# A change to a kernel

A Trainium2 kernel in Tile for eight cores. Each change is traced through the code before it is run; then its result is given, and at the end why.

## The inputs

From the reference program:

~~~python
kernel_name = 'mk_sandwich_d1_jaxref_r4_0c3b91'
_drawn_inputs = setup_float32
def setup_float32(seed: int=0):
    np.random.seed(seed)
    _w = jnp.asarray
    def _L0_attn_setup():
        import jax, jax.numpy as jnp
        import numpy as np
        D_MODEL = 256
        H = 16
        DH = D_MODEL // H
        WIN = 7
        PAD = WIN // 2
        B, L = (2, 1024)
        key = jax.random.key(0)
        ks = jax.random.split(key, 12)
        s = lambda k, shape: jax.random.normal(k, shape, dtype=jnp.float32) * 0.02
        return {'x': jax.random.normal(ks[0], (B, L, D_MODEL), dtype=jnp.float32), 'wq': s(ks[1], (D_MODEL, D_MODEL)), 'wk': s(ks[2], (D_MODEL, D_MODEL)), 'wv': s(ks[3], (D_MODEL, D_MODEL)), 'wo': s(ks[4], (D_MODEL, D_MODEL)), 'bo': s(ks[5], (D_MODEL,)), 'cw1': s(ks[6], (H, 32, 1)), 'cb1': s(ks[7], (H, 32)), 'cw2': s(ks[8], (H, 32, 32)), 'cb2': s(ks[9], (H, 32)), 'cw3': s(ks[10], (H, 1, 32)), 'cb3': s(ks[11], (H, 1))}
    _L0_attn_in = _L0_attn_setup()
    def _L0_ffn_setup():
        import jax, jax.numpy as jnp
        import numpy as np
        B, T, D, H, E = (4, 512, 256, 512, 8)
        TOP_K = int(E * 0.25)
        key = jax.random.key(0)
        ks = jax.random.split(key, 6)
        x = jax.random.normal(ks[0], (B, T, D), dtype=jnp.float32)
        gate = jax.random.normal(ks[1], (D, E), dtype=jnp.float32)
        W1 = jax.random.normal(ks[2], (E, D, H), dtype=jnp.float32) * D ** (-0.5)
        b1 = jnp.zeros((E, H), dtype=jnp.float32)
        W2 = jax.random.normal(ks[3], (E, H, D), dtype=jnp.float32) * H ** (-0.5)
        b2 = jnp.zeros((E, D), dtype=jnp.float32)
        return {'x': x, 'gate': gate, 'W1': W1, 'b1': b1, 'W2': W2, 'b2': b2}
    _L0_ffn_in = _L0_ffn_setup()
    _d = {'L0_attn_x': _L0_attn_in['x'], 'L0_attn_wq': _L0_attn_in['wq'], 'L0_attn_wk': _L0_attn_in['wk'], 'L0_attn_wv': _L0_attn_in['wv'], 'L0_attn_wo': _L0_attn_in['wo'], 'L0_attn_bo': _L0_attn_in['bo'], 'L0_attn_cw1': _L0_attn_in['cw1'], 'L0_attn_cb1': _L0_attn_in['cb1'], 'L0_attn_cw2': _L0_attn_in['cw2'], 'L0_attn_cb2': _L0_attn_in['cb2'], 'L0_attn_cw3': _L0_attn_in['cw3'], 'L0_attn_cb3': _L0_attn_in['cb3'], 'L0_ffn_gate': _L0_ffn_in['gate'], 'L0_ffn_W1': _L0_ffn_in['W1'], 'L0_ffn_b1': _L0_ffn_in['b1'], 'L0_ffn_W2': _L0_ffn_in['W2'], 'L0_ffn_b2': _L0_ffn_in['b2']}
    _x0 = _d['L0_attn_x']
    _d['L0_attn_x'] = jax.random.normal(jax.random.fold_in(jax.random.key(0), 1), (4, 1024, 256), dtype=_x0.dtype)
    del _x0
    return _d
def setup_float32(seed=0):
    import zlib
    import numpy as np
    out = dict(_drawn_inputs(seed))
    spreads = {'L0_ffn_b1': (0.0, 0.1), 'L0_ffn_b2': (0.0, 0.1)}
    factors = {'L0_attn_cw1': 26.175,
     'L0_attn_cb1': 64.0,
     'L0_attn_cw2': 21.86,
     'L0_attn_cb2': 53.43,
     'L0_attn_cw3': 23.31,
     'L0_attn_cb3': 8.0}
    for name, (base, spread) in spreads.items():
        noise = np.random.default_rng([zlib.crc32(name.encode()), seed]).standard_normal(out[name].shape)
        drawn = base * np.exp(spread * noise) if base else spread * noise
        out[name] = jnp.asarray(drawn.astype(out[name].dtype))
    for name, factor in factors.items():
        out[name] = (out[name] * factor).astype(out[name].dtype)
    return out
def setup_inputs():
    return {k: jnp.asarray(v).astype(jnp.bfloat16) for k, v in setup_float32(0).items()}
~~~

## The kernel

This version passes the check below.

~~~python
import numpy as np
import ml_dtypes
import concourse.bass as bass
import concourse.tile as tile
from concourse import mybir
from concourse.libnrt import PhysicalAddress, get_dma_mask_from_physical, logical_to_physical_core_id
F32 = mybir.dt.float32
BF16 = mybir.dt.bfloat16
F16 = mybir.dt.float16
ALU = mybir.AluOpType
ACT = mybir.ActivationFunctionType
AX = mybir.AxisListType
W = 7
TOK = 512
HT = 256
KW = HT + 6
D = 256
E = 8
HID = 512
DSC = 1024.0
def input_shard_spec():
    return {}
def _consts():
    r = np.arange(112)
    rw, rh = r // 16, r % 16
    sel = np.zeros((112, W, 2, 128), np.float32)
    for w in range(W):
        for c in range(2):
            for ch in range(128):
                sel[w * 16 + c * 8 + ch // 16, w, c, ch] = 1.0
    sel = sel.reshape(112, W * 2 * 128)
    same = DSC * (rh[:, None] == rh[None, :]).astype(np.float32)
    wmask = (rw[:, None] == np.arange(W)[None, :]).astype(np.float32)
    rep = (np.arange(16)[:, None] == rh[None, :]).astype(np.float32)
    bones = (np.arange(128)[:, None] // 16 == np.arange(8)[None, :]).astype(np.float32)
    ident = np.eye(128, dtype=np.float32)
    halo = np.ones((8, 12), np.float32)
    for r_ in range(8):
        halo[r_, 0:3] = r_ % 2
        halo[r_, 9:12] = 1 - r_ % 2
    pos = np.broadcast_to(np.linspace(0, 1, W, dtype=np.float32)[None], (128, W))
    parts = (("pos", pos), ("wmask", wmask), ("rep", rep), ("same", same), ("same_eps", same * 1e-9))
    cf = np.zeros((128, sum(a.shape[1] for _, a in parts)), np.float32)
    o = {}
    k = 0
    for nm, a in parts:
        cf[: a.shape[0], k : k + a.shape[1]] = a
        o[nm] = (k, a.shape[1])
        k += a.shape[1]
    return sel, np.concatenate([ident, bones], 1), cf, o, halo
def kernel(tc, ins, outs):
    nc = tc.nc
    out = outs[0]
    x, wq, wk, wv, wo, bo = (ins["L0_attn_" + n] for n in ("x", "wq", "wk", "wv", "wo", "bo"))
    cw1, cb1, cw2, cb2, cw3, cb3 = (ins["L0_attn_" + n] for n in ("cw1", "cb1", "cw2", "cb2", "cw3", "cb3"))
    gate, W1, b1, W2, b2 = (ins["L0_ffn_" + n] for n in ("gate", "W1", "b1", "W2", "b2"))
    xf = x.rearrange("b l d -> (b l) d")
    of = out.rearrange("b l d -> (b l) d")
    sel_np, idb_np, cf_np, cfo, halo_np = _consts()
    sel_d = nc.inline_tensor(sel_np.astype(np.float16), name="c_sel")
    idb_d = nc.inline_tensor(idb_np.astype(ml_dtypes.bfloat16), name="c_idb")
    cf_d = nc.inline_tensor(cf_np, name="c_cf")
    halo_d = nc.inline_tensor(halo_np, name="c_halo")
    pid = nc.sync.partition_id()
    from contextlib import ExitStack
    with ExitStack() as ctx:
        cst = ctx.enter_context(tc.tile_pool(name="cst", bufs=1))
        wrk = ctx.enter_context(tc.tile_pool(name="wrk", bufs=2))
        ps = ctx.enter_context(tc.tile_pool(name="ps", bufs=2, space=bass.MemoryType.PSUM))
        pacc = ctx.enter_context(tc.tile_pool(name="pacc", bufs=1, space=bass.MemoryType.PSUM))
        ms = ExitStack()
        ms.enter_context(tc.manual_schedule())
        nc.scalar.preload_act_table_set("natural_log_exp_and_others")
        idb = cst.tile([128, 136], BF16, name="idb")
        nc.scalar.dma_start(idb[:], idb_d[:, :])
        wn = [cst.tile([128, 2, D], BF16, name=f"wn{i}") for i in range(4)]
        for i, w_ in ((1, wk), (0, wq)):
            nc.scalar.dma_start(wn[i][:], w_.rearrange("(m p) i -> p m i", p=128))
        cft = cst.tile([128, cf_np.shape[1]], F32, name="cft")
        nc.scalar.dma_start(cft[:], cf_d[:, :])
        x_h = [cst.tile([128, 2, D], BF16, name=f"x_{h}") for h in range(2)]
        xh = cst.tile([12, D], BF16, name="xh")
        hstart = (pid // 2) * 1024 + 512 - (pid % 2) * 3
        nc.sync.dma_start(x_h[0][:], xf[bass.ds(pid * TOK, HT), :].rearrange("(t p) d -> p t d", p=128))
        nc.sync.dma_start(xh[3:9, :], xf[bass.ds(pid * TOK + HT - 3, 6), :])
        nc.sync.dma_start(xh[0:3, :], xf[bass.ds(hstart, 3), :])
        nc.sync.dma_start(xh[9:12, :], xf[bass.ds(hstart, 3), :])
        hm = cst.tile([12, 1], F32, name="hm")
        nc.sync.dma_start(hm[:], halo_d[bass.ds(pid, 1), :].rearrange("a b -> b a"))
        def cf(nm, p=128):
            k, n = cfo[nm]
            return cft[0:p, k : k + n]
        nc.sync.dma_start(x_h[1][:], xf[bass.ds(pid * TOK + HT, HT), :].rearrange("(t p) d -> p t d", p=128))
        nc.sync.dma_start(wn[2][:], wv.rearrange("(m p) i -> p m i", p=128))
        nc.sync.dma_start(wn[3][:], wo.rearrange("(m p) i -> p m i", p=128))
        sel = cst.tile([112, W * 2, 128], F16, name="sel")
        nc.sync.dma_start(sel[:], sel_d[:, :].rearrange("p (a b) -> p a b", b=128))
        gate_sb = cst.tile([128, 2, E], BF16, name="gate_sb")
        nc.sync.dma_start(gate_sb[:], gate.rearrange("(k p) e -> p k e", p=128))
        b1b = cst.tile([32, 128], BF16, name="b1b")
        nc.sync.dma_start(b1b[:], b1.rearrange("e (m p) -> (e m) p", p=128))
        b2_sb = cst.tile([8, D], BF16, name="b2_sb")
        nc.sync.dma_start(b2_sb[:], b2[:, :])
        w1s = [cst.tile([128, 2, HID], BF16, name=f"w1_{e}") for e in range(E)]
        w2s = [cst.tile([128, 4, D], BF16, name=f"w2_{e}") for e in range(E)]
        for e in range(E):
            nc.sync.dma_start(w1s[e][:], W1[e].rearrange("(k p) h -> p k h", p=128))
            nc.sync.dma_start(w2s[e][:], W2[e].rearrange("(k p) d -> p k d", p=128))
        bd = cst.tile([128, 4, 4, 32], BF16, name="bd")
        nc.gpsimd.memset(bd[:], 0.0)
        w3 = cst.tile([128, 64], BF16, name="w3")
        nc.gpsimd.memset(w3[:], 0.0)
        cw2b = cst.tile([128, 4, 32], BF16, name="cw2b")
        nc.gpsimd.dma_start(cw2b[:], cw2.rearrange("(g a) j i -> (a j) g i", g=4))
        cv = cst.tile([16, 128], BF16, name="cv")
        nc.gpsimd.dma_start(cv[0:4, :], cw1.rearrange("(g a) i o -> g (a i o)", g=4))
        nc.gpsimd.dma_start(cv[4:8, :], cb1.rearrange("(g a) i -> g (a i)", g=4))
        nc.gpsimd.dma_start(cv[8:12, :], cb2.rearrange("(g a) i -> g (a i)", g=4))
        nc.gpsimd.dma_start(cv[12:16, :], cw3.rearrange("(g a) o i -> g (a o i)", g=4))
        cb3b = cst.tile([16, 1], BF16, name="cb3b")
        with nc.allow_non_contiguous_dma("tiny conn bias"):
            nc.gpsimd.dma_start(cb3b[:], cb3[:, :])
        bo_sb = cst.tile([1, D], BF16, name="bo_sb")
        nc.gpsimd.dma_start(bo_sb[:], bo.rearrange("(a d) -> a d", a=1))
        c16 = cst.tile([128, 136], F16, name="c16")
        id16 = c16[:, 0:128]
        bones = c16[:, 128:136]
        idf = cst.tile([128, 128], F32, name="idf")
        identf = idf[:]
        dum = cst.tile([128, 512], F16, name="dum")
        nc.vector.memset(dum[:], 0.0)
        ones = cst.tile([1, 128], F16, name="ones")
        nc.vector.memset(ones[:], 1.0)
        onec = cst.tile([128, 1], BF16, name="onec")
        nc.vector.memset(onec[:], 1.0)
        epst = cst.tile([128, 1], F32, name="epst")
        nc.vector.memset(epst[:], 1e-5)
        nc.vector.tensor_copy(c16[:], idb[:])
        def warm(n, cols, tag="y"):
            pool = pacc if tag in ("y", "s") else ps
            d_ = pool.tile([128, 512], F32, name="dmy", tag=tag)
            for _ in range(n):
                nc.tensor.matmul(d_[:, 0:cols], dum[:, 0:128], dum[:, 0:cols], start=True, stop=True)
        def rstd_of(var, n, nm):
            l = wrk.tile([128, n], F32, name="ln_" + nm, tag=f"ln_t{n}", bufs=3)
            nc.scalar.activation(l[:], var, ACT.Ln, bias=epst[:])
            r = wrk.tile([128, n], F32, name="rs_" + nm, tag=f"rs_t{n}", bufs=4)
            nc.scalar.activation(r[:], l[:], ACT.Exp, scale=-0.5)
            return r
        st = cst.tile([128, 5, 6], F32, name="st")
        mvA = cst.tile([128, 3, 2], F32, name="mvA")
        mvB = cst.tile([128, 2, 2], F32, name="mvB")
        nc.vector.memset(mvA[:, 2, :], 1.0)
        xnT = [cst.tile([128, 2, KW], F16, name=f"xnT{h}") for h in range(2)]
        xn = [cst.tile([128, 2, D], F16, name=f"xn{h}") for h in range(2)]
        xnh = cst.tile([12, D], F16, name="xnh")
        mn = cst.tile([128, 4], F32, name="mn")
        nb = cst.tile([128, 2], F32, name="nb")
        def ln1A():
            for t in range(2):
                nc.vector.bn_stats(st[:, t], x_h[0][:, t])
            nc.vector.bn_aggr(mvA[:, 0], st[:, 0])
            nc.vector.bn_stats(st[0:12, 4], xh[:])
            nc.vector.bn_aggr(mvA[:, 1], st[:, 1])
            nc.vector.bn_aggr(mvA[0:12, 2], st[0:12, 4])
            rs = rstd_of(mvA[:, :, 1], 3, "l10")
            nc.gpsimd.tensor_scalar(mn[:, 0:2], mvA[:, 0:2, 0], -1.0, None, ALU.mult)
            yield
            for t in range(2):
                nc.vector.tensor_scalar(xn[0][:, t], x_h[0][:, t], mvA[:, t, 0:1], rs[:, t : t + 1], ALU.subtract, ALU.mult)
            nc.vector.tensor_tensor(rs[0:12, 2:3], rs[0:12, 2:3], hm[:], ALU.mult)
            nc.vector.tensor_scalar(xnh[:], xh[:], mvA[0:12, 2, 0:1], rs[0:12, 2:3], ALU.subtract, ALU.mult)
            yield
            px = [ps.tile([128, HT], F16, name="px", tag=("f1", "f2")[k]) for k in range(2)]
            pxh = ps.tile([128, 2, 16], F16, name="pxh", tag="e")
            for t in range(2):
                for k in range(2):
                    nc.tensor.transpose(px[k][:, t * 128 : (t + 1) * 128], xn[0][:, t, k * 128 : (k + 1) * 128], id16)
            for k in range(2):
                nc.tensor.transpose(pxh[:, k, 0:12], xnh[:, k * 128 : (k + 1) * 128], id16[0:12, 0:12])
            nc.vector.tensor_copy(xnT[0][:, 0, 3 : 3 + HT], px[0][:])
            nc.scalar.copy(xnT[0][:, 1, 3 : 3 + HT], px[1][:])
            nc.vector.tensor_copy(xnT[0][:, :, 0:3], pxh[:, :, 0:3])
            nc.vector.tensor_copy(xnT[0][:, :, 3 + HT :], pxh[:, :, 6:9])
            nc.vector.tensor_copy(xnT[1][:, :, 0:3], pxh[:, :, 3:6])
            nc.vector.tensor_copy(xnT[1][:, :, 3 + HT :], pxh[:, :, 9:12])
            yield
        def ln1B():
            for t in range(2):
                nc.vector.bn_stats(st[:, 2 + t], x_h[1][:, t])
            for t in range(2):
                nc.vector.bn_aggr(mvB[:, t], st[:, 2 + t])
            nc.gpsimd.tensor_scalar(mn[:, 2:4], mvB[:, :, 0], -1.0, None, ALU.mult)
            yield
            rs = rstd_of(mvB[:, :, 1], 2, "l11")
            nc.gpsimd.tensor_tensor(nb[:], mn[:, 2:4], rs[:], ALU.mult)
            yield
            for t in range(2):
                nc.scalar.activation(xn[1][:, t], x_h[1][:, t], ACT.Identity, scale=rs[:, t : t + 1], bias=nb[:, t : t + 1])
                yield
            px = ps.tile([128, 2, HT], F16, name="px", tag="f1")
            for t in range(2):
                for k in range(2):
                    nc.tensor.transpose(px[:, k, t * 128 : (t + 1) * 128], xn[1][:, t, k * 128 : (k + 1) * 128], id16)
            nc.scalar.copy(xnT[1][:, :, 3 : 3 + HT], px[:])
            yield
        wT = cst.tile([128, 3, 2, D], BF16, name="wT")
        woT = cst.tile([128, 2, D], F16, name="woT")
        def wtrans(i):
            pt = ps.tile([128, 2, D], BF16, name="pt", tag="f2")
            for m in range(2):
                for k in range(2):
                    nc.tensor.transpose(pt[:, k, m * 128 : (m + 1) * 128], wn[i][:, m, k * 128 : (k + 1) * 128], idb[:, 0:128])
            return pt
        qT = [cst.tile([128, 2, HT], F16, name=f"qT{h}") for h in range(2)]
        kT = [cst.tile([128, 2, KW], F16, name=f"kT{h}") for h in range(2)]
        kT1 = [cst.tile([128, 2, KW], F16, name=f"kT1{h}") for h in range(2)]
        vT = [cst.tile([128, 2, KW], F16, name=f"vT{h}") for h in range(2)]
        vT1 = [cst.tile([128, 2, KW], F16, name=f"vT1{h}") for h in range(2)]
        def qkv(h):
            def kv(i, dst, dst1):
                for m in range(2):
                    pk = ps.tile([128, KW], F32, name="pk", tag="f1" if h or m == 0 else "f2")
                    for k in range(2):
                        nc.tensor.matmul(pk[:], wT[:, i, k, m * 128 : (m + 1) * 128], xnT[h][:, k], start=(k == 0), stop=(k == 1))
                    if m or h or i == 2:
                        nc.scalar.copy(dst[:, m], pk[:])
                    else:
                        nc.vector.tensor_copy(dst[:, m], pk[:])
                nc.gpsimd.tensor_copy(dst1[:, :, 0 : KW - 1], dst[:, :, 1:KW])
            kv(1, kT[h], kT1[h])
            yield
            pq = ps.tile([128, 2, HT], F32, name="pq", tag="f1" if h else "e")
            for m in range(2):
                for k in range(2):
                    nc.tensor.matmul(pq[:, m], wT[:, 0, k, m * 128 : (m + 1) * 128], xnT[h][:, k, 3 : 3 + HT], start=(k == 0), stop=(k == 1))
            nc.scalar.copy(qT[h][:], pq[:])
            yield
            kv(2, vT[h], vT1[h])
            yield
        cn = {}
        lnc = cst.tile([112, 1], F32, name="lnc")
        Dm = cst.tile([112, 112], F16, name="Dm")
        def conn():
            pcv = ps.tile([128, 16], BF16, name="pcv", tag="f1")
            nc.tensor.transpose(pcv[:], cv[:], idb[0:16, 0:16])
            cvT = cst.tile([128, 4, 4], F32, name="cvT")
            nc.vector.tensor_copy(cvT[:], pcv[:].rearrange("p (a b) -> p a b", a=4))
            for a in range(4):
                nc.gpsimd.tensor_copy(bd[32 * a : 32 * a + 32, :, a, :], cw2b[32 * a : 32 * a + 32])
            h1 = cst.tile([128, 4, W], F32, name="h1")
            nc.gpsimd.tensor_tensor(h1[:], cvT[:, 0].unsqueeze(2).to_broadcast([128, 4, W]), cf("pos").unsqueeze(1).to_broadcast([128, 4, W]), ALU.mult)
            nc.gpsimd.tensor_tensor(h1[:], h1[:], cvT[:, 1].unsqueeze(2).to_broadcast([128, 4, W]), ALU.add)
            for a in range(4):
                nc.gpsimd.tensor_copy(w3[32 * a : 32 * a + 32, a::20], cvT[32 * a : 32 * a + 32, 3])
            cb3f = cst.tile([16, 1], F32, name="cb3f")
            nc.gpsimd.tensor_copy(cb3f[:], cb3b[:])
            yield
            pbd = ps.tile([128, 4, 128], BF16, name="pbd", tag="e")
            for g in range(4):
                nc.tensor.transpose(pbd[:, g], bd[:, g].rearrange("p a b -> p (a b)"), idb[:, 0:128])
            h1b = cst.tile([128, 4, W], F16, name="h1b")
            nc.scalar.activation(h1b[:], h1[:], ACT.Gelu)
            yield
            bdT = cst.tile([128, 4, 128], BF16, name="bdT")
            nc.scalar.copy(bdT[:], pbd[:])
            yield
            ph = ps.tile([128, 4, W], F32, name="ph", tag="f1")
            for g in range(4):
                nc.tensor.matmul(ph[:, g], bdT[:, g], h1b[:, g], start=True, stop=True)
            h2 = cst.tile([128, 4, W], F32, name="h2")
            nc.vector.tensor_tensor(h2[:], ph[:], cvT[:, 2].unsqueeze(2).to_broadcast([128, 4, W]), ALU.add)
            h2b = cst.tile([128, 4, W], F16, name="h2b")
            nc.scalar.activation(h2b[:], h2[:], ACT.Gelu)
            nc.scalar.preload_act_table_set("natural_log_exp_and_others")
            yield
            pc = ps.tile([16, W], F32, name="pc", tag="f1")
            for g in range(4):
                nc.tensor.matmul(pc[:], w3[:, g * 16 : g * 16 + 16], h2b[:, g], start=(g == 0), stop=(g == 3))
            cc = cst.tile([16, W], F32, name="cc")
            nc.vector.tensor_scalar(cc[:], pc[:], cb3f[:], None, ALU.add)
            cm = cst.tile([16, 1], F32, name="cm")
            nc.vector.tensor_reduce(cm[:], cc[:], AX.X, ALU.max, negate=True)
            ce = cst.tile([16, W], F32, name="ce")
            cs = cst.tile([16, 1], F32, name="cs")
            nc.scalar.activation(ce[:], cc[:], ACT.Exp, bias=cm[:], accum_out=cs[:])
            cl = cst.tile([16, 1], F32, name="cl")
            nc.scalar.activation(cl[:], cs[:], ACT.Ln)
            yield
            lc = cst.tile([16, W], F32, name="lc")
            nc.vector.tensor_scalar(lc[:], cc[:], cm[:], cl[:], ALU.add, ALU.subtract)
            yield
            pcr = ps.tile([112, W], F32, name="pcr", tag="f1")
            nc.tensor.matmul(pcr[:], cf("rep", 16), lc[:], start=True, stop=True)
            cm7 = cst.tile([112, W], F32, name="cm7")
            nc.vector.tensor_tensor(cm7[:], pcr[:], cf("wmask", 112), ALU.mult)
            yield
            nc.vector.reduce_sum(lnc[:], cm7[:], axis=AX.X)
            cve = cst.tile([112, 1], F32, name="cve")
            nc.scalar.activation(cve[:], lnc[:], ACT.Exp)
            yield
            nc.vector.scalar_tensor_tensor(Dm[:], cf("same", 112), cve[:], cf("same_eps", 112), ALU.mult, ALU.add)
            yield
        b1T = cst.tile([128, 32], F32, name="b1T")
        boc = cst.tile([1, 2, D], F16, name="boc")
        def wo_prep():
            pws = ps.tile([128, 2], F32, name="pws", tag="f1")
            for k in range(2):
                for m in range(2):
                    nc.tensor.matmul(pws[:, k : k + 1], wn[3][:, m, k * 128 : (k + 1) * 128], onec[:], start=(m == 0), stop=(m == 1))
            pt = wtrans(3)
            bs = cst.tile([1, 1], F32, name="bs")
            nc.vector.reduce_sum(bs[:], bo_sb[:], axis=AX.X)
            ws = cst.tile([128, 2], F32, name="ws")
            nc.vector.tensor_scalar(ws[:], pws[:], -1.0 / D, None, ALU.mult)
            nc.vector.tensor_scalar(bs[:], bs[:], -1.0 / D, None, ALU.mult)
            for k in range(2):
                nc.vector.tensor_scalar(woT[:, k], pt[:, k], ws[:, k : k + 1], None, ALU.add)
            nc.vector.tensor_scalar(boc[:], bo_sb[:].unsqueeze(1).to_broadcast([1, 2, D]), bs[:], None, ALU.add)
            yield
            pb1 = ps.tile([128, 32], BF16, name="pb1", tag="f1")
            nc.tensor.transpose(pb1[:], b1b[:], idb[0:32, 0:32])
            nc.vector.tensor_copy(b1T[:], pb1[:])
            yield
        def shifted(a, a1, h, w):
            return a[h][:, :, w : w + HT] if w % 2 == 0 else a1[h][:, :, w - 1 : w - 1 + HT]
        x1 = [cst.tile([128, 2, D], F32, name=f"x1{h}") for h in range(2)]
        xn2T = [cst.tile([128, 2, HT], F16, name=f"xn2T{h}") for h in range(2)]
        G = [cst.tile([128, 2, E], F32, name=f"G{h}") for h in range(2)]
        gT = [cst.tile([8, HT], F16, name=f"gT{h}") for h in range(2)]
        def attn_scores(h, lag):
            pss = pacc.tile([128, 2, W, 16], F32, name="pss", tag="s")
            pend = []
            def mm(w, pr):
                for m in range(2):
                    for t in range(2):
                        nc.tensor.matmul(pss[:, t, w, m * 8 : m * 8 + 8], pr[:, m, t * 128 : (t + 1) * 128], bones, start=True, stop=True)
            for w in [0, 2, 4, 6, 1, 3, 5]:
                pr = wrk.tile([128, 2, HT], F16, name="pr", bufs=5)
                nc.vector.tensor_tensor(pr[:], qT[h][:], shifted(kT, kT1, h, w), ALU.mult)
                pend.append((w, pr))
                if len(pend) > lag:
                    mm(*pend.pop(0))
                yield
            while pend:
                mm(*pend.pop(0))
            yield
            mx = wrk.tile([128, 2, 16], F32, name="mx")
            nc.vector.tensor_reduce(mx[:], pss[:].rearrange("p t w h -> p t h w"), AX.X, ALU.max)
            sd = wrk.tile([128, 2, W, 16], F32, name="sd")
            for t in range(2):
                nc.vector.tensor_tensor(sd[:, t], pss[:, t], mx[:, t].unsqueeze(1).to_broadcast([128, W, 16]), ALU.subtract)
            cn["sd", h] = sd
            yield
        def softmax(h):
            sd = cn["sd", h]
            psT = ps.tile([112, HT], F32, name="psT", tag="e")
            for t in range(2):
                nc.tensor.transpose(psT[:, t * 128 : (t + 1) * 128], sd[:, t].rearrange("p w h -> p (w h)"), identf)
            eT = wrk.tile([112, HT], F16, name="eT")
            nc.scalar.activation(eT[:], psT[:], ACT.Exp, scale=0.25)
            yield
            pden = ps.tile([112, HT], F32, name="pden", tag="e")
            nc.tensor.matmul(pden[:], Dm[:], eT[:], start=True, stop=True)
            lnd = wrk.tile([112, HT], F32, name="lnd")
            nc.scalar.activation(lnd[:], pden[:], ACT.Ln, scale=1.0 / DSC)
            yield
            df = wrk.tile([112, HT], F32, name="df")
            nc.vector.scalar_tensor_tensor(df[:], psT[:], 0.25, lnd[:], ALU.mult, ALU.subtract)
            fT = wrk.tile([112, HT], F16, name="fT")
            nc.scalar.activation(fT[:], df[:], ACT.Exp, bias=lnc[:])
            cn["fT", h] = fT
            yield
        def attn_av(h, lag):
            fT = cn["fT", h]
            pav = pacc.tile([128, 2, HT], F32, name="pav", tag="y")
            pend = []
            order = [0, 2, 4, 6, 1, 3, 5]
            def mm(w, u):
                nc.tensor.matmul(pav[:], id16, u[:], start=(w == 0), stop=(w == 5))
            for i, w in enumerate(order):
                pe = ps.tile([128, 2, HT], F32, name="pe", tag="e" if h or i % 4 < 2 else "f2")
                for m in range(2):
                    nc.tensor.matmul(pe[:, m], sel[:, w * 2 + m], fT[:], start=True, stop=True)
                u = wrk.tile([128, 2, HT], F16, name="u", bufs=6)
                if i % 3 == 0 or (h == 0 and i % 2 == 0):
                    nc.vector.tensor_tensor(u[:], pe[:], shifted(vT, vT1, h, w), ALU.mult)
                else:
                    eb = wrk.tile([128, 2, HT], F16, name="eb", bufs=3)
                    nc.scalar.copy(eb[:], pe[:])
                    nc.vector.tensor_tensor(u[:], eb[:], shifted(vT, vT1, h, w), ALU.mult)
                pend.append((w, u))
                if len(pend) > lag:
                    mm(*pend.pop(0))
                yield
            while pend:
                mm(*pend.pop(0))
                if h:
                    yield
            py = [ps.tile([128, D], F32, name="py", tag="e") for t in range(2)]
            for t in range(2):
                nc.tensor.matmul(py[t][:], ones[:], boc[:, t], start=True, stop=False)
            av = wrk.tile([128, 2, HT], F16, name="av")
            nc.vector.tensor_copy(av[:, 0], pav[:, 0])
            nc.scalar.copy(av[:, 1], pav[:, 1])
            yield
            for t in range(2):
                for m in range(2):
                    nc.tensor.matmul(py[t][:], av[:, m, t * 128 : (t + 1) * 128], woT[:, m], start=False, stop=(m == 1))
            cn["py", h] = py
            yield
        def post(h):
            py = cn["py", h]
            r1, r2, v2 = [], [], []
            for t in range(2):
                v1 = wrk.tile([128, 2], F32, name="v1", bufs=4)
                s1 = wrk.tile([128, 6], F32, name="s1", bufs=4)
                nc.vector.bn_stats(s1[:], py[t][:])
                nc.vector.bn_aggr(v1[:], s1[:])
                r1.append(rstd_of(v1[:, 1:2], 1, "y1"))
            yield
            for t in range(2):
                nc.vector.scalar_tensor_tensor(x1[h][:, t], py[t][:], r1[t][:], x_h[h][:, t], ALU.mult, ALU.add)
                sq2 = wrk.tile([128, D], BF16, name="sq2", tag="sq", bufs=3)
                v2 = wrk.tile([128, 1], F32, name="v2", bufs=4)
                nc.scalar.activation(sq2[:], x1[h][:, t], ACT.Square, bias=mn[:, 2 * h + t : 2 * h + t + 1], accum_out=v2[:])
                l2 = wrk.tile([128, 1], F32, name="l2", bufs=4)
                nc.scalar.activation(l2[:], v2[:], ACT.Ln, scale=1.0 / D, bias=epst[:])
                r2.append(wrk.tile([128, 1], F32, name="r2", bufs=4))
                nc.scalar.activation(r2[t][:], l2[:], ACT.Exp, scale=-0.5)
            yield
            xn2 = wrk.tile([128, 2, D], F16, name="xn2")
            for t in range(2):
                nc.vector.tensor_scalar(xn2[:, t], x1[h][:, t], mn[:, 2 * h + t : 2 * h + t + 1], r2[t][:], ALU.add, ALU.mult)
            yield
            px2 = [ps.tile([128, HT], F16, name="px2", tag="e") for k in range(2)]
            for t in range(2):
                for k in range(2):
                    nc.tensor.transpose(px2[k][:, t * 128 : (t + 1) * 128], xn2[:, t, k * 128 : (k + 1) * 128], id16)
            nc.vector.tensor_copy(xn2T[h][:, 0], px2[0][:])
            nc.scalar.copy(xn2T[h][:, 1], px2[1][:])
            yield
        acc = [[cst.tile([128, D], F32, name=f"acc{h}{t}") for t in range(2)] for h in range(2)]
        def gating(h):
            plg = ps.tile([128, 2, E], F32, name="plg", tag="e")
            for t in range(2):
                for k in range(2):
                    nc.tensor.matmul(plg[:, t], xn2T[h][:, k, t * 128 : (t + 1) * 128], gate_sb[:, k], start=(k == 0), stop=(k == 1))
            yield
            sh = [128, 2, E]
            lg = wrk.tile(sh, F32, name="lg")
            nc.vector.tensor_copy(lg[:], plg[:])
            top = wrk.tile(sh, F32, name="top")
            for t in range(2):
                nc.vector.max(top[:, t], lg[:, t])
            lm = wrk.tile(sh, F32, name="lm")
            nc.vector.tensor_tensor(lm[:], lg[:], top[:, :, 0:1].to_broadcast(sh), ALU.subtract)
            le = wrk.tile(sh, F32, name="le")
            nc.scalar.activation(le[:], lm[:], ACT.Exp)
            msk = wrk.tile(sh, F32, name="msk")
            nc.vector.tensor_tensor(msk[:], lg[:], top[:, :, 1:2].to_broadcast(sh), ALU.is_ge)
            yield
            S = wrk.tile([128, 2], F32, name="S")
            nc.vector.reduce_sum(S[:], le[:], axis=AX.X)
            gm = wrk.tile(sh, F32, name="gm")
            nc.vector.tensor_tensor(gm[:], le[:], msk[:], ALU.mult)
            S2 = wrk.tile([128, 2], F32, name="S2")
            nc.vector.reduce_sum(S2[:], gm[:], axis=AX.X)
            nc.vector.scalar_tensor_tensor(S2[:], S[:], 1e-12, S2[:], ALU.mult, ALU.max)
            nc.vector.reciprocal(S2[:], S2[:])
            nc.vector.tensor_tensor(G[h][:], gm[:], S2[:].unsqueeze(2).to_broadcast(sh), ALU.mult)
            Gb = wrk.tile(sh, F16, name="Gb")
            nc.vector.tensor_copy(Gb[:], G[h][:])
            yield
            pgt = ps.tile([8, HT], F16, name="pgt", tag="e")
            for t in range(2):
                nc.tensor.transpose(pgt[:, t * 128 : (t + 1) * 128], Gb[:, t], id16)
            nc.vector.tensor_copy(gT[h][:], pgt[:])
            yield
            pb = ps.tile([128, 2, D], F32, name="pb", tag="e")
            for t in range(2):
                nc.tensor.matmul(pb[:, t], gT[h][:, t * 128 : (t + 1) * 128], b2_sb[:], start=True, stop=True)
            for t in range(2):
                nc.scalar.copy(acc[h][t][:], pb[:, t])
            yield
        hTs = {}
        def w1_unit(h, e, mm2):
            if mm2 == 0:
                hTs[h, e] = wrk.tile([128, 4, HT], BF16, name="hT", bufs=9)
            hT = hTs[h, e]
            p1 = ps.tile([128, 2, HT], F32, name="p1", tag="f1")
            for m_ in range(2):
                m = mm2 * 2 + m_
                for k in range(2):
                    nc.tensor.matmul(p1[:, m_], w1s[e][:, k, m * 128 : (m + 1) * 128], xn2T[h][:, k], start=(k == 0), stop=(k == 1))
            for m_ in range(2):
                m = mm2 * 2 + m_
                b = b1T[:, e * 4 + m : e * 4 + m + 1]
                if (m == 3 and e % 2 == 0) if h == 0 else m % 2:
                    nc.vector.tensor_scalar(hT[:, m], p1[:, m_], b, 0.0, ALU.add, ALU.max)
                else:
                    nc.scalar.activation(hT[:, m], p1[:, m_], ACT.Relu, bias=b)
        def w2_unit(h, e, t):
            p2 = ps.tile([128, D], F32, name="p2", tag="f2")
            for k in range(4):
                nc.tensor.matmul(p2[:], hTs[h, e][:, k, t * 128 : (t + 1) * 128], w2s[e][:, k], start=(k == 0), stop=(k == 3))
            nc.vector.scalar_tensor_tensor(acc[h][t][:], p2[:], G[h][:, t, e : e + 1], acc[h][t][:], ALU.mult, ALU.add)
        def ffn(h):
            T0 = tail(1, 0)
            if h == 0:
                for e in range(E + 3):
                    for i in range(2):
                        if e < E:
                            w1_unit(h, e, i)
                            yield
                        if e > 2:
                            w2_unit(h, e - 3, i)
                            yield
            else:
                for e in range(E):
                    for i in range(2):
                        w1_unit(h, e, i)
                        yield
                for t in range(2):
                    for e in range(E):
                        w2_unit(h, e, t)
                        if t == 1 and e in (1, 3):
                            next(T0)
                        yield
        fin = {}
        def tail(h, t):
            s_ = wrk.tile([128, 6], F32, name="s3", bufs=4)
            v_ = wrk.tile([128, 2], F32, name="v3", bufs=4)
            nc.vector.bn_stats(s_[:], acc[h][t][:])
            nc.vector.bn_aggr(v_[:], s_[:])
            r_ = rstd_of(v_[:, 1:2], 1, "y2")
            yield
            a2 = wrk.tile([128, D], F32, name="a2", bufs=2)
            nc.vector.tensor_scalar(a2[:], acc[h][t][:], v_[:, 0:1], r_[:], ALU.subtract, ALU.mult)
            nc.vector.tensor_tensor(fin[h, t], a2[:], x1[h][:, t], ALU.add)
            yield
        def run(main, filler=(), ratio=1.0):
            fl = iter(filler)
            c = 0.0
            for _ in main:
                c += ratio
                while c >= 1.0:
                    c -= 1.0
                    next(fl, None)
            for _ in fl:
                pass
        def chain(*gs):
            for g in gs:
                yield from g
        def wev(i, eng):
            pt = wtrans(i)
            if eng:
                nc.scalar.copy(wT[:, i], pt[:])
            else:
                nc.vector.tensor_copy(wT[:, i], pt[:])
        finA = cst.tile([128, 2, D], BF16, name="finA")
        finB = [cst.tile([128, D], BF16, name=f"finB{t}") for t in range(2)]
        for t in range(2):
            fin[0, t] = finA[:, t]
            fin[1, t] = finB[t][:]
        def go(g, n=1):
            for _ in range(n):
                next(g, None)
        warm(4, 512)
        wev(1, True)
        wev(0, True)
        warm(5, 512)
        L = ln1A()
        go(L)
        nc.scalar.preload_act_table_set("gelu_and_others")
        nc.gpsimd.tensor_copy(idf[:], idb[:, 0:128])
        C = conn()
        go(C)
        warm(2, 512)
        go(L, 2)
        go(C)
        L1 = ln1B()
        go(L1)
        warm(2, 512)
        Q = qkv(0)
        go(Q, 2)
        go(C)
        wev(2, True)
        S = attn_scores(0, 1)
        WO = wo_prep()
        go(S, 2)
        go(C)
        go(Q)
        go(S, 2)
        warm(1, 512)
        go(C)
        go(S, 2)
        warm(1, 512)
        go(C)
        go(S)
        go(L1)
        go(C)
        go(S, 2)
        go(C)
        go(L1)
        go(C)
        SM = softmax(0)
        go(SM)
        go(L1)
        warm(2, 512)
        go(WO)
        go(SM)
        go(L1)
        warm(1, 512)
        go(SM)
        warm(2, 512)
        AV = attn_av(0, 2)
        Q1 = qkv(1)
        go(AV, 3)
        go(WO)
        go(Q1)
        go(AV, 2)
        go(Q1)
        go(AV, 20)
        P = post(0)
        S1 = attn_scores(1, 2)
        go(P)
        warm(4, 512, "f2")
        go(P)
        go(S1)
        warm(2, 512, "f2")
        go(P)
        go(S1)
        go(P)
        ms.close()
        for g in (gating(0), Q1, S1, softmax(1), attn_av(1, 1), post(1), gating(1), ffn(0), tail(0, 0), tail(0, 1), ffn(1), tail(1, 1)):
            for _ in g:
                pass
        ev = [cst.tile([128, 8, 2, D], BF16, name="evA")] + [cst.tile([128, 8, D], BF16, name=f"evB{t}") for t in range(2)]
        srcs = [finA, finB[0], finB[1]]
        def dram(t, r0, r1):
            return of[r0 * TOK : r1 * TOK, :].rearrange("(r t p) d -> p r t d", p=128, t=4)[:, :, t]
        with tc.collective(replica_groups=[list(range(8))], shared_outs=[a[:] for a in ev], sems=3) as cc_:
            for arm in tc.SwitchCoreId([mybir.EngineType.Pool, mybir.EngineType.SP], n=256):
                rank = arm.logical % 8
                if rank == 0:
                    cc_.wait_entry_barrier(synchronizes=[a[:] for a in ev])
                    tot = 0
                    for r in range(1, 8):
                        src = logical_to_physical_core_id(arm.logical - rank + r, arm.node_id_4)
                        tot += bin(get_dma_mask_from_physical(src, arm.pa.phys)).count("1")
                    for i in range(3):
                        if i == 0:
                            for t in range(2):
                                nc.sync.dma_start(dram(t, 0, 1), finA[:, t].unsqueeze(1))
                        else:
                            nc.sync.dma_start(dram(1 + i, 0, 1), finB[i - 1][:].unsqueeze(1))
                        cc_.wait_inc(cc_.sems[i], tot, acquire=[ev[i][:]])
                        if i == 0:
                            for t in range(2):
                                nc.sync.dma_start(dram(t, 1, 8), ev[0][:, 1:8, t])
                        else:
                            nc.sync.dma_start(dram(1 + i, 1, 8), ev[i][:, 1:8])
                else:
                    dst = logical_to_physical_core_id(arm.logical - rank, arm.node_id_4)
                    pa = PhysicalAddress.from_phys(dst, node_id=arm.node_id_4)
                    for i in range(3):
                        cc_.remote_dma(
                            ev[i][:, rank],
                            srcs[i][:],
                            remote_sem=cc_.sems[i],
                            pid=pa.pnc,
                            routing_id=pa.rid,
                            dma_engine_mask=get_dma_mask_from_physical(arm.pa.phys, dst),
                        )
~~~

## The check

Each version is built for the chip and then run in the instruction-level simulator with its race detector on. The run must end, and the outputs must be finite and agree with the reference within bounds. A version can fail by a data race, a semaphore race, a deadlock, NaN or inf, wrong values, a read of memory that it has not written, or a refusal by the build. The simulator fills memory that was never written with NaN and refuses most reads of bytes that still belong to an earlier tile. Tile gives a tile its slot at its first write; tiles of one tag take their slots in the order in which the code first writes them, while other ready work may be reordered; a deadlock over slots is found when the kernel is built.

## Change 1, to the kernel above

~~~diff
--- before.py
+++ after.py
@@ -182,6 +182,7 @@
             nc.scalar.copy(xnT[0][:, 1, 3 : 3 + HT], px[1][:])
             nc.vector.tensor_copy(xnT[0][:, :, 0:3], pxh[:, :, 0:3])
             nc.vector.tensor_copy(xnT[0][:, :, 3 + HT :], pxh[:, :, 6:9])
+            yield
             nc.vector.tensor_copy(xnT[1][:, :, 0:3], pxh[:, :, 3:6])
             nc.vector.tensor_copy(xnT[1][:, :, 3 + HT :], pxh[:, :, 9:12])
             yield
@@ -206,8 +207,8 @@
             yield
         wT = cst.tile([128, 3, 2, D], BF16, name="wT")
         woT = cst.tile([128, 2, D], F16, name="woT")
-        def wtrans(i):
-            pt = ps.tile([128, 2, D], BF16, name="pt", tag="f2")
+        def wtrans(i, tag="f2"):
+            pt = ps.tile([128, 2, D], BF16, name="pt", tag=tag)
             for m in range(2):
                 for k in range(2):
                     nc.tensor.transpose(pt[:, k, m * 128 : (m + 1) * 128], wn[i][:, m, k * 128 : (k + 1) * 128], idb[:, 0:128])
@@ -217,27 +218,19 @@
         kT1 = [cst.tile([128, 2, KW], F16, name=f"kT1{h}") for h in range(2)]
         vT = [cst.tile([128, 2, KW], F16, name=f"vT{h}") for h in range(2)]
         vT1 = [cst.tile([128, 2, KW], F16, name=f"vT1{h}") for h in range(2)]
-        def qkv(h):
-            def kv(i, dst, dst1):
-                for m in range(2):
-                    pk = ps.tile([128, KW], F32, name="pk", tag="f1" if h or m == 0 else "f2")
-                    for k in range(2):
-                        nc.tensor.matmul(pk[:], wT[:, i, k, m * 128 : (m + 1) * 128], xnT[h][:, k], start=(k == 0), stop=(k == 1))
-                    if m or h or i == 2:
-                        nc.scalar.copy(dst[:, m], pk[:])
-                    else:
-                        nc.vector.tensor_copy(dst[:, m], pk[:])
-                nc.gpsimd.tensor_copy(dst1[:, :, 0 : KW - 1], dst[:, :, 1:KW])
-            kv(1, kT[h], kT1[h])
-            yield
-            pq = ps.tile([128, 2, HT], F32, name="pq", tag="f1" if h else "e")
-            for m in range(2):
-                for k in range(2):
-                    nc.tensor.matmul(pq[:, m], wT[:, 0, k, m * 128 : (m + 1) * 128], xnT[h][:, k, 3 : 3 + HT], start=(k == 0), stop=(k == 1))
-            nc.scalar.copy(qT[h][:], pq[:])
-            yield
-            kv(2, vT[h], vT1[h])
-            yield
+        def proj(h, i, m, tag, eng):
+            n = HT if i == 0 else KW
+            pk = ps.tile([128, KW], F32, name="pk", tag=tag)
+            for k in range(2):
+                nc.tensor.matmul(pk[:, 0:n], wT[:, i, k, m * 128 : (m + 1) * 128], xnT[h][:, k, 3 : 3 + HT] if i == 0 else xnT[h][:, k], start=(k == 0), stop=(k == 1))
+            d_ = (qT, kT, vT)[i][h][:, m]
+            if eng:
+                nc.scalar.copy(d_, pk[:, 0:n])
+            else:
+                nc.vector.tensor_copy(d_, pk[:, 0:n])
+        def shift(i, h):
+            a, b_ = ((kT, kT1), (vT, vT1))[i - 1]
+            nc.gpsimd.tensor_copy(b_[h][:, :, 0 : KW - 1], a[h][:, :, 1:KW])
         cn = {}
         lnc = cst.tile([112, 1], F32, name="lnc")
         Dm = cst.tile([112, 112], F16, name="Dm")
@@ -265,7 +258,7 @@
             bdT = cst.tile([128, 4, 128], BF16, name="bdT")
             nc.scalar.copy(bdT[:], pbd[:])
             yield
-            ph = ps.tile([128, 4, W], F32, name="ph", tag="f1")
+            ph = ps.tile([128, 4, W], F32, name="ph", tag="e")
             for g in range(4):
                 nc.tensor.matmul(ph[:, g], bdT[:, g], h1b[:, g], start=True, stop=True)
             h2 = cst.tile([128, 4, W], F32, name="h2")
@@ -274,7 +267,7 @@
             nc.scalar.activation(h2b[:], h2[:], ACT.Gelu)
             nc.scalar.preload_act_table_set("natural_log_exp_and_others")
             yield
-            pc = ps.tile([16, W], F32, name="pc", tag="f1")
+            pc = ps.tile([16, W], F32, name="pc", tag="e")
             for g in range(4):
                 nc.tensor.matmul(pc[:], w3[:, g * 16 : g * 16 + 16], h2b[:, g], start=(g == 0), stop=(g == 3))
             cc = cst.tile([16, W], F32, name="cc")
@@ -289,8 +282,7 @@
             yield
             lc = cst.tile([16, W], F32, name="lc")
             nc.vector.tensor_scalar(lc[:], cc[:], cm[:], cl[:], ALU.add, ALU.subtract)
-            yield
-            pcr = ps.tile([112, W], F32, name="pcr", tag="f1")
+            pcr = ps.tile([112, W], F32, name="pcr", tag="e")
             nc.tensor.matmul(pcr[:], cf("rep", 16), lc[:], start=True, stop=True)
             cm7 = cst.tile([112, W], F32, name="cm7")
             nc.vector.tensor_tensor(cm7[:], pcr[:], cf("wmask", 112), ALU.mult)
@@ -308,17 +300,20 @@
             for k in range(2):
                 for m in range(2):
                     nc.tensor.matmul(pws[:, k : k + 1], wn[3][:, m, k * 128 : (k + 1) * 128], onec[:], start=(m == 0), stop=(m == 1))
-            pt = wtrans(3)
+            pt = wtrans(3, "f1")
+            yield
             bs = cst.tile([1, 1], F32, name="bs")
             nc.vector.reduce_sum(bs[:], bo_sb[:], axis=AX.X)
             ws = cst.tile([128, 2], F32, name="ws")
             nc.vector.tensor_scalar(ws[:], pws[:], -1.0 / D, None, ALU.mult)
+            yield
             nc.vector.tensor_scalar(bs[:], bs[:], -1.0 / D, None, ALU.mult)
+            nc.vector.tensor_scalar(boc[:], bo_sb[:].unsqueeze(1).to_broadcast([1, 2, D]), bs[:], None, ALU.add)
+            yield
             for k in range(2):
-                nc.vector.tensor_scalar(woT[:, k], pt[:, k], ws[:, k : k + 1], None, ALU.add)
-            nc.vector.tensor_scalar(boc[:], bo_sb[:].unsqueeze(1).to_broadcast([1, 2, D]), bs[:], None, ALU.add)
-            yield
-            pb1 = ps.tile([128, 32], BF16, name="pb1", tag="f1")
+                nc.scalar.activation(woT[:, k], pt[:, k], ACT.Identity, bias=ws[:, k : k + 1])
+                yield
+            pb1 = ps.tile([128, 32], BF16, name="pb1", tag="f2")
             nc.tensor.transpose(pb1[:], b1b[:], idb[0:32, 0:32])
             nc.vector.tensor_copy(b1T[:], pb1[:])
             yield
@@ -347,6 +342,8 @@
             yield
             mx = wrk.tile([128, 2, 16], F32, name="mx")
             nc.vector.tensor_reduce(mx[:], pss[:].rearrange("p t w h -> p t h w"), AX.X, ALU.max)
+            if h == 0:
+                yield
             sd = wrk.tile([128, 2, W, 16], F32, name="sd")
             for t in range(2):
                 nc.vector.tensor_tensor(sd[:, t], pss[:, t], mx[:, t].unsqueeze(1).to_broadcast([128, W, 16]), ALU.subtract)
@@ -534,10 +531,10 @@
             nc.vector.bn_stats(s_[:], acc[h][t][:])
             nc.vector.bn_aggr(v_[:], s_[:])
             r_ = rstd_of(v_[:, 1:2], 1, "y2")
-            yield
             a2 = wrk.tile([128, D], F32, name="a2", bufs=2)
-            nc.vector.tensor_scalar(a2[:], acc[h][t][:], v_[:, 0:1], r_[:], ALU.subtract, ALU.mult)
-            nc.vector.tensor_tensor(fin[h, t], a2[:], x1[h][:, t], ALU.add)
+            nc.vector.tensor_scalar(a2[:], acc[h][t][:], v_[:, 0:1], None, ALU.subtract)
+            yield
+            nc.vector.scalar_tensor_tensor(fin[h, t], a2[:], r_[:], x1[h][:, t], ALU.mult, ALU.add)
             yield
         def run(main, filler=(), ratio=1.0):
             fl = iter(filler)
@@ -552,8 +549,8 @@
         def chain(*gs):
             for g in gs:
                 yield from g
-        def wev(i, eng):
-            pt = wtrans(i)
+        def wev(i, eng, tag="f2"):
+            pt = wtrans(i, tag)
             if eng:
                 nc.scalar.copy(wT[:, i], pt[:])
             else:
@@ -574,66 +571,88 @@
         go(L)
         nc.scalar.preload_act_table_set("gelu_and_others")
         nc.gpsimd.tensor_copy(idf[:], idb[:, 0:128])
+        go(L)
         C = conn()
         go(C)
-        warm(2, 512)
-        go(L, 2)
+        warm(1, 512)
+        go(L)
         go(C)
         L1 = ln1B()
         go(L1)
-        warm(2, 512)
-        Q = qkv(0)
-        go(Q, 2)
-        go(C)
-        wev(2, True)
+        warm(1, 512)
+        proj(0, 0, 0, "f1", 1)
+        proj(0, 1, 0, "f2", 0)
+        proj(0, 0, 1, "f1", 1)
+        proj(0, 1, 1, "f2", 0)
+        go(C)
+        shift(1, 0)
+        wev(2, True, "e")
         S = attn_scores(0, 1)
         WO = wo_prep()
-        go(S, 2)
-        go(C)
-        go(Q)
-        go(S, 2)
+        go(S, 3)
+        go(C)
+        warm(2, 512)
+        go(S, 1)
+        go(C)
+        go(L)
+        proj(0, 2, 0, "f1", 1)
+        proj(0, 2, 1, "f2", 1)
+        shift(2, 0)
+        go(S)
+        go(WO)
         warm(1, 512)
-        go(C)
-        go(S, 2)
+        go(S)
         warm(1, 512)
-        go(C)
         go(S)
+        warm(1, 512)
+        go(S)
+        go(S)
+        go(C)
         go(L1)
-        go(C)
-        go(S, 2)
-        go(C)
-        go(L1)
+        go(S)
+        warm(2, 512)
         go(C)
         SM = softmax(0)
         go(SM)
+        go(C)
+        go(L1)
+        go(WO)
+        warm(2, 512)
+        go(SM)
+        go(L1)
+        warm(3, 512)
+        go(SM)
+        go(WO)
         go(L1)
         warm(2, 512)
-        go(WO)
-        go(SM)
-        go(L1)
-        warm(1, 512)
-        go(SM)
-        warm(2, 512)
         AV = attn_av(0, 2)
-        Q1 = qkv(1)
         go(AV, 3)
         go(WO)
-        go(Q1)
         go(AV, 2)
-        go(Q1)
+        go(WO)
         go(AV, 20)
         P = post(0)
+        go(P)
+        proj(1, 1, 0, "f1", 1)
+        warm(2, 512, "f2")
+        proj(1, 1, 1, "f1", 1)
+        go(P)
+        shift(1, 1)
+        proj(1, 0, 0, "f1", 0)
+        warm(2, 512, "f2")
+        proj(1, 0, 1, "f1", 0)
+        go(P)
         S1 = attn_scores(1, 2)
-        go(P)
-        warm(4, 512, "f2")
-        go(P)
-        go(S1)
-        warm(2, 512, "f2")
-        go(P)
         go(S1)
         go(P)
         ms.close()
-        for g in (gating(0), Q1, S1, softmax(1), attn_av(1, 1), post(1), gating(1), ffn(0), tail(0, 0), tail(0, 1), ffn(1), tail(1, 1)):
+        def qv():
+            go(WO)
+            proj(1, 2, 0, "f1", 1)
+            proj(1, 2, 1, "f1", 1)
+            shift(2, 1)
+            yield
+        for g in (qv(), gating(0), S1, softmax(1), attn_av(1, 1), post(1), gating(1), ffn(0), tail(0, 0), tail(0, 1), ffn(1), tail(1, 1)):
             for _ in g:
                 pass
         ev = [cst.tile([128, 8, 2, D], BF16, name="evA")] + [cst.tile([128, 8, D], BF16, name=f"evB{t}") for t in range(2)]
~~~

### Trace

1. Hunks in order.
- `ln1A`: a new `yield` before the two `xnT[1]` halo copies. It touches `pxh` (tag "e").
- `wtrans`, `wev`: the tag becomes a parameter.
- `qkv` is replaced by `proj` (one `pk` per projection and m) and `shift`.
- `conn`: `ph`, `pc`, `pcr` move from "f1" to "e"; one yield is dropped.
- `wo_prep`: `pt` moves to "f1", four yields are added, `woT` is written by ScalarE, `pb1` moves to "f2".
- `attn_scores`: an extra yield for h == 0 after `mx`.
- `tail`: the arithmetic is split as `a2 = acc - mean`, then `a2 * r_ + x1`.
- The `go` sequence is rewritten, and `qv` replaces `Q1` in the final list.

2. Does every `go` reach the segment that its readers need? `conn` now has 8 segments: c1 pcv, c2 pbd, c3 bdT, c4 ph, c5 pc, c6 lc and pcr, c7 lnc, c8 Dm. The calls are: after `C = conn()`; after L's third; after the four projs; after `go(S, 3)`; after `go(S, 1)`; before the second `go(L1)`; before `SM = softmax(0)`; after the first `go(SM)`. That makes eight. `Dm` is written at c8, and the second `go(SM)` reads it in `nc.tensor.matmul(pden[:], Dm[:], eT[:]`. `lnc` comes at c7, before its read in the third `go(SM)`.

3. `attn_scores(0)` has 7 loop yields, one drain, one after `mx`, one after `sd`: 10. The calls are 3, 1, 1 (after `shift(2, 0)`), 1, 1, 1, 1, then 1 after `go(L1)`: 10. `cn["sd", 0]` therefore exists at the first `go(SM)`.

4. `wo_prep` has 6 segments: pws/pt, ws, boc, woT[0], woT[1], pb1. Five `go(WO)` calls precede `go(AV, 20)`, and the sixth is in `qv`. `woT` and `boc` are first read by the `py` matmuls after AV's seven w trips; only five trips have run when segment 5 is issued. `b1T` is written in `qv`, first in the list, ahead of `ffn(0)`. No reader comes early.

5. `ln1A` has 4 segments, and there are four `go(L)`: one before the gelu preload, one before `C`, one after `warm(1, 512)`, one after c5. `ln1B` has 5: stats, rs, two activations, px. There are five `go(L1)`, the last after the third `go(WO)`. All of `xnT[1]` is thus written before `proj(1, 1, 0, ...)`. `xnT[0]` is complete in L's third segment: columns 3 to 258, 0:3 and 259:262 are all ahead of the new yield. `proj(0, ...)` reads only that.

6. New names. `proj` with i == 0 uses n = 256 and `xnT[h][:, k, 3 : 3 + HT]`; otherwise n = 262 with the full row. `pk` is 262 fp32 = 1048 bytes, within one 2 KiB bank. `wT[:, 0]` and `wT[:, 1]` come from the first two `wev`, `wT[:, 2]` from `wev(2, True, "e")` ahead of `proj(0, 2, ...)`. `shift(1, 0)` follows both K projections; odd w first appears on the fifth `go(S)`, after it. `shift(2, 0)` precedes AV. For h = 1, K, its shift and Q precede `go(S1)`; V comes in `qv`, before `attn_av(1, 1)`. Nothing remaining names `qkv`, `Q` or `Q1`.

7. Tag "e", two slots. First-write order: `pxh`, `pbd`, `pt` of wev(2), `ph`, `pc`, then L's fourth segment reads `pxh`, then `pcr`, `psT`, `pden`. Can `pt` get a slot while `pxh` still has readers ahead? If `pt` had to take `pxh`'s slot, TensorE would stop at wev(2); the DVE would stop at `h2`, which needs `ph` from TensorE; and the `pxh` copies sit behind `h2` on the DVE queue: a cycle. However, slots come from a free pool. `pbd`'s only reader, `nc.scalar.copy(bdT[:], pbd[:])` in c3, is issued just before wev(2), so its slot returns first and `pt` takes it. `pt` is read by the `wT[:, 2]` copy, then `ph` reuses the slot, is read by `h2`, then `pc`, read by `cc`. One slot circulates while `pxh` holds the other. After L's fourth segment both are available, and `psT` with `pden` fit. This closes by free-pool allocation; strict rotation would have closed the cycle.

8. Tag "f1", two slots. Order: `pcv`, `px[0]`, `proj(0,0,0)`, `proj(0,0,1)`, `proj(0,2,0)`, `proj(0,2,1)`, `pws`, `pt`, L1's `px`, then h = 1 projections. `pws` and `pt` occupy both slots from the first `go(WO)`. The next f1 tile is L1's `px` at the fifth `go(L1)`. `pws` was last read by `nc.vector.tensor_scalar(ws[:], pws[:], ...` in the second `go(WO)`, which is earlier. `pt` stays until the fifth `go(WO)`, ahead of `proj(1, 1, 0, "f1", 1)`. No cycle, in either allocation scheme. Tag "f2": each `pk`, `pe`, `dmy` and `pb1` is consumed in its own segment, so it always frees.

9. Operands. `woT` by `ACT.Identity` reads bf16 PSUM and takes `ws` as an SBUF per-partition fp32 bias. The Trainium skill's PSUM page permits ScalarE reads of PSUM at any dtype, at a multiple of the element size. `pws` and `pt` are separate tiles in separate banks, so DVE and ScalarE reads do not collide. `shift` copies SBUF to SBUF on GpSimd. No GpSimd operand is in PSUM.

10. Activation tables. Gelu runs in c2 and c4, and c4 ends with the natural-log preload. Is any Ln or Exp issued between? L's rs precedes the gelu preload; L1's rs is its second segment, after c6. Between the preloads there are only copies and Gelu, so no table is missing.

11. `tail`: `a2` is fp32, `nc.vector.scalar_tensor_tensor(fin[h, t], a2[:], r_[:], x1[h][:, t], ALU.mult, ALU.add)` gives (acc - mean) * r + x1, the same value. Both SBUF tensor inputs start at partition 0, so the differing-quadrant hang of the Trainium skill's VectorE page does not arise. `T0` is advanced twice at t == 1, e = 1 and 3: `acc[1][0]` finished in the t = 0 loop, and the second call writes `fin[1, 0]`. Two segments, two calls.

12. `post(0)` has 4 segments and four `go(P)`, so `xn2T[0]` is complete before `gating(0)`. `go(AV, 20)` runs AV to its end, and `cn["py", 0]` is set before `go(P)`. Between `py`'s creation and its last read in the second `go(P)`, only f1 and f2 tiles are made; `px2` in "e" comes in the fourth. Clean.

13. Weighing. No read before its write, no illegal operand and no lost segment turned up. The riskiest access is the delayed read of `pxh` across `pt`, `ph` and `pc`; it is closed by `nc.scalar.copy(bdT[:], pbd[:])` freeing the other "e" slot. If that failed, it would be a slot deadlock at build. The forecast is that the version passes.

Verdict before the run: it passes the check (chance of passing: 80 in 100).

### Result

The version passed the check.

## Why change 1 passed

A near version deadlocked:

~~~text
concourse.bass_interp.DeadlockException: Deadlock detected!
Tile pcr_453 (needed by I-454, InstMatmult from kernel.py::286) is waiting for a slot of tag 'f1' of pool 'ps' (bufs=2); all of that tag's slots are held by pt_422, pws_417.
If the tiles on a line above must be live at the same time, raise bufs= for their tag or give some of them another tag.
Core 0, ins I-456, InstTensorTensor from kernel.py::288 deadlocked waiting for instruction I-454, InstMatmult from kernel.py::286 to complete in instruction I-456
Core 0, ins I-463, InstTensorTensor from kernel.py::349 deadlocked waiting for instruction I-456, InstTensorTensor from kernel.py::288 to start in instruction I-463
[cut]
~~~

From that version to this one:

~~~diff
--- before.py
+++ after.py
@@ -283,5 +283,5 @@
             lc = cst.tile([16, W], F32, name="lc")
             nc.vector.tensor_scalar(lc[:], cc[:], cm[:], cl[:], ALU.add, ALU.subtract)
-            pcr = ps.tile([112, W], F32, name="pcr", tag="f1")
+            pcr = ps.tile([112, W], F32, name="pcr", tag="e")
             nc.tensor.matmul(pcr[:], cf("rep", 16), lc[:], start=True, stop=True)
             cm7 = cst.tile([112, W], F32, name="cm7")
~~~

The easiest break is the slot of `pcr`. In the changed `wo_prep`, the first segment makes `pws` and, through `wtrans(3, "f1")`, `pt`: both "f1" slots of `ps`. Their readers now come later: `ws` reads `pws` in the second `go(WO)`, and the `woT` activations, which need `ws`, read `pt` in the fourth and fifth. The sixth `go(C)`, which creates `pcr`, lies between the first and second `go(WO)`.

With `pcr` on "f1", its matmul I-454 waits for a slot. `cm7`, the tensor_tensor I-456, waits for I-454, and the DVE queue holds I-463, the `sd` subtraction, behind it. `ws` is issued later still, so neither slot returns. The message names the holders, `pt_422` and `pws_417`, and this waiting chain; that `ws` stands behind I-456 comes from the code order. The build finds the cycle, so nothing reaches a chip.

`pcr = ps.tile([112, W], F32, name="pcr", tag="e")` prevents it. By then `ph` and `pc` have been read by `h2` and `cc`, and the fourth `go(L)` has issued the last reads of `pxh`, all earlier on DVE. In the kernel before the change, `pcr` also used "f1", but `pws` was read inside one `wo_prep` segment, and `pt` was on "f2".

The trace in hindsight. The forecast was right. Step 8 decided it: `pws` and `pt` fill both "f1" slots from the first `go(WO)`, and the next "f1" tile is L1's `px`, after `ws` has read `pws`. Step 7 placed `pcr` on "e" after `pxh`'s last read; it did not say what "f1" would have done, which the near run shows.

Two loose limits are false as worded. Step 5's "`proj(0, ...)` reads only that": it also reads `wT`. Step 12's "only f1 and f2 tiles are made": `post` also makes SBUF tiles such as `v1` and `s1`; among PSUM tiles the claim holds. Step 6's "fifth `go(S)`" is the fifth segment of `S`, which the third such call runs, and step 8 says that `dmy` is consumed, although nothing reads it: its slot returns once its matmuls are done. None of these changes the outcome.

Step 7's alternative of strict rotation was not run. The pass settles that `pt` of `wev(2, True, "e")` gets a slot.

To carry over. When a helper's reads are moved into later segments of a manual schedule, list every tile of the same tag first written between its allocation and its last read, and check that the reader does not sit on an engine queue behind an instruction that waits for such a tile, unless another slot of the tag comes free for that tile without the reader.
